# Retuned attention schedule: a third row-max unit per pair copied by the Scalar engine and folded by Pool, with new value-part positions and widths

A Trainium2 kernel in raw Bass, reviewed for correctness before it was run.

## The reference

~~~python
import numpy as np
import jax
import jax.numpy as jnp
def _softmax(x, axis=-1):
    return jax.nn.softmax(x, axis=axis)
def _gelu(x):
    return jax.nn.gelu(x, approximate=True)
def _silu(x):
    return jax.nn.silu(x)
def _sigmoid(x):
    return jax.nn.sigmoid(x)
def _layernorm(x, axis=-1, eps=1e-05):
    m = jnp.mean(x, axis=axis, keepdims=True)
    v = jnp.var(x, axis=axis, keepdims=True)
    return (x - m) / jnp.sqrt(v + eps)
def _scatter_add(tgt, idx, src, axis=0):
    return tgt.at[idx].add(src)
def _segment_sum(src, seg, n):
    return jax.ops.segment_sum(src, seg, n)
kernel_name = 'mk_prb_d1_jaxref_r4_6e888b'
def setup_inputs(seed: int=0):
    np.random.seed(seed)
    _w = jnp.asarray
    def _L0_attn_setup():
        import jax, jax.numpy as jnp
        import numpy as np
        D_MODEL = 256
        N_HEADS = 16
        HEAD_DIM = D_MODEL // N_HEADS
        BATCH = 2
        SEQ = 512
        def _alibi_bias(seq_len, n_heads, dtype):
            slopes = 1.0 / 2.0 ** (jnp.arange(n_heads, dtype=dtype) / n_heads)
            rel = jnp.arange(seq_len, dtype=dtype)[None, :] - jnp.arange(seq_len, dtype=dtype)[:, None]
            return slopes[:, None, None] * rel[None, :, :]
        key = jax.random.key(seed)
        ks = jax.random.split(key, 9)
        s = 0.02
        return {'x': jax.random.normal(ks[0], (BATCH, SEQ, D_MODEL), dtype=jnp.float32), 'Wq': jax.random.normal(ks[1], (D_MODEL, D_MODEL), dtype=jnp.float32) * s, 'bq': jnp.zeros((D_MODEL,), dtype=jnp.float32), 'Wk': jax.random.normal(ks[2], (D_MODEL, D_MODEL), dtype=jnp.float32) * s, 'bk': jnp.zeros((D_MODEL,), dtype=jnp.float32), 'Wv': jax.random.normal(ks[3], (D_MODEL, D_MODEL), dtype=jnp.float32) * s, 'bv': jnp.zeros((D_MODEL,), dtype=jnp.float32), 'Wo': jax.random.normal(ks[4], (D_MODEL, D_MODEL), dtype=jnp.float32) * s, 'bo': jnpp_zeros() if False else jnp.zeros((D_MODEL,), dtype=jnp.float32)}
    _L0_attn_in = _L0_attn_setup()
    def _L0_ffn_setup():
        import jax, jax.numpy as jnp
        import numpy as np
        B, T, C = (4, 512, 256)
        E = 8
        K = 2
        H = 352
        HS = 352 * 2
        key = jax.random.key(seed)
        k = jax.random.split(key, 8)
        s = 0.02
        return {'x': jax.random.normal(k[0], (B, T, C), jnp.float32), 'Wg': jax.random.normal(k[1], (C, E), jnp.float32) * s, 'W1': jax.random.normal(k[2], (E, C, H), jnp.float32) * s, 'W2': jax.random.normal(k[3], (E, C, H), jnp.float32) * s, 'W3': jax.random.normal(k[4], (E, H, C), jnp.float32) * s, 'Ws1': jax.random.normal(k[5], (C, HS), jnp.float32) * s, 'Ws2': jax.random.normal(k[6], (C, HS), jnp.float32) * s, 'Ws3': jax.random.normal(k[7], (HS, C), jnp.float32) * s}
    _L0_ffn_in = _L0_ffn_setup()
    _d = {'L0_attn_x': _L0_attn_in['x'], 'L0_attn_Wq': _L0_attn_in['Wq'], 'L0_attn_bq': _L0_attn_in['bq'], 'L0_attn_Wk': _L0_attn_in['Wk'], 'L0_attn_bk': _L0_attn_in['bk'], 'L0_attn_Wv': _L0_attn_in['Wv'], 'L0_attn_bv': _L0_attn_in['bv'], 'L0_attn_Wo': _L0_attn_in['Wo'], 'L0_attn_bo': _L0_attn_in['bo'], 'L0_ffn_Wg': _L0_ffn_in['Wg'], 'L0_ffn_W1': _L0_ffn_in['W1'], 'L0_ffn_W2': _L0_ffn_in['W2'], 'L0_ffn_W3': _L0_ffn_in['W3'], 'L0_ffn_Ws1': _L0_ffn_in['Ws1'], 'L0_ffn_Ws2': _L0_ffn_in['Ws2'], 'L0_ffn_Ws3': _L0_ffn_in['Ws3']}
    _x0 = _d['L0_attn_x']
    _d['L0_attn_x'] = jax.random.normal(jax.random.fold_in(jax.random.key(seed), 1), (8, 1024, 256), dtype=_x0.dtype)
    del _x0
    return _d
def reference(L0_attn_x, L0_attn_Wq, L0_attn_bq, L0_attn_Wk, L0_attn_bk, L0_attn_Wv, L0_attn_bv, L0_attn_Wo, L0_attn_bo, L0_ffn_Wg, L0_ffn_W1, L0_ffn_W2, L0_ffn_W3, L0_ffn_Ws1, L0_ffn_Ws2, L0_ffn_Ws3):
    def _L0_attn_ref(x, Wq, bq, Wk, bk, Wv, bv, Wo, bo):
        import jax, jax.numpy as jnp
        import numpy as np
        D_MODEL = 256
        N_HEADS = 16
        HEAD_DIM = D_MODEL // N_HEADS
        BATCH = 2
        SEQ = 512
        def _alibi_bias(seq_len, n_heads, dtype):
            slopes = 1.0 / 2.0 ** (jnp.arange(n_heads, dtype=dtype) / n_heads)
            rel = jnp.arange(seq_len, dtype=dtype)[None, :] - jnp.arange(seq_len, dtype=dtype)[:, None]
            return slopes[:, None, None] * rel[None, :, :]
        B, S, D = x.shape
        H, Hd = (N_HEADS, HEAD_DIM)
        scale = Hd ** (-0.5)
        Q = (x @ Wq + bq).reshape(B, S, H, Hd)
        K = (x @ Wk + bk).reshape(B, S, H, Hd)
        V = (x @ Wv + bv).reshape(B, S, H, Hd)
        scores = jnp.einsum('bqhd,bkhd->bhqk', Q, K) * scale
        scores = scores + _alibi_bias(S, H, x.dtype)[None]
        attn = jax.nn.softmax(scores, axis=-1)
        out = jnp.einsum('bhqk,bkhd->bqhd', attn, V).reshape(B, S, D)
        return out @ Wo + bo
    def _L0_ffn_ref(x, Wg, W1, W2, W3, Ws1, Ws2, Ws3):
        import jax, jax.numpy as jnp
        import numpy as np
        B, T, C = (4, 512, 256)
        E = 8
        K = 2
        H = 352
        HS = 352 * 2
        b, t, c = x.shape
        xf = x.reshape(-1, c)
        n = xf.shape[0]
        router = xf @ Wg
        top_logits, idx = jax.lax.top_k(router, K)
        probs = jax.nn.softmax(top_logits.astype(jnp.float32), axis=-1).astype(x.dtype)
        w = jnp.zeros((n, E), x.dtype).at[jnp.arange(n)[:, None], idx].add(probs)
        h = jax.nn.silu(jnp.einsum('tc,ech->eth', xf, W1)) * jnp.einsum('tc,ech->eth', xf, W2)
        y = jnp.einsum('eth,ehc,te->tc', h, W3, w)
        y = y.reshape(b, t, c)
        hs = jax.nn.silu(xf @ Ws1) * (xf @ Ws2)
        y = y + (hs @ Ws3).reshape(b, t, c)
        return y
    x = L0_attn_x
    xn = _layernorm(x, axis=-1)
    x = x + _L0_attn_ref(xn, L0_attn_Wq, L0_attn_bq, L0_attn_Wk, L0_attn_bk, L0_attn_Wv, L0_attn_bv, L0_attn_Wo, L0_attn_bo) + _L0_ffn_ref(xn, L0_ffn_Wg, L0_ffn_W1, L0_ffn_W2, L0_ffn_W3, L0_ffn_Ws1, L0_ffn_Ws2, L0_ffn_Ws3)
    return x
_drawn_inputs = setup_inputs
def setup_inputs(seed=0):
    import zlib
    import numpy as np
    out = dict(_drawn_inputs(seed))
    spreads = {'L0_attn_bq': (0.0, 2.0),
     'L0_attn_bk': (0.0, 2.0),
     'L0_attn_bv': (0.0, 0.392),
     'L0_attn_bo': (0.0, 0.1)}
    factors = {'L0_attn_Wq': 8.0,
     'L0_attn_Wk': 8.0,
     'L0_ffn_Wg': 4.662,
     'L0_ffn_W1': 4.072,
     'L0_ffn_W2': 4.033,
     'L0_ffn_W3': 4.029,
     'L0_ffn_Ws1': 3.24,
     'L0_ffn_Ws2': 3.211,
     'L0_ffn_Ws3': 3.213}
    for name, (base, spread) in spreads.items():
        noise = np.random.default_rng([zlib.crc32(name.encode()), seed]).standard_normal(out[name].shape)
        drawn = base * np.exp(spread * noise) if base else spread * noise
        out[name] = jnp.asarray(drawn.astype(out[name].dtype))
    for name, factor in factors.items():
        out[name] = (out[name] * factor).astype(out[name].dtype)
    return out
~~~

## The kernel before

This version passed the check below.

Parts that the change does not touch are left out, as marked.

~~~python
from contextlib import ExitStack
import numpy as np
import concourse.bass as bass
from concourse import mybir
F32 = mybir.dt.float32
F32R = mybir.dt.float32r
I32 = mybir.dt.int32
ALU = mybir.AluOpType
ACT = mybir.ActivationFunctionType
AX = mybir.AxisListType
P = 128
NB, S, D = 8, 1024, 256
N = NB * S
NH, HD = 16, 16
NE, HE = 8, 352
HC = ((0, 128), (128, 128), (256, 96))
GT = 512
NG = N // GT
NT = N // P
BT = 256
NBLK = (2 * N - NE) // BT + NE
NSLOT = NBLK * BT
NCMP = N // BT
NPAIR = NB * NH // 2
NUP = 3 * NBLK
RAW = 4 * HE + 3 * D
W2_AT, W3_AT = 2 * HE, 4 * HE
PIECES = ((0, W2_AT), (W2_AT, W3_AT), (W3_AT, RAW))
SX = 2 * D
SHARED = (((0, SX), (SX, 2 * SX), (2 * SX, 3 * SX)), ((0, SX), (SX, 2 * SX), (2 * SX, 3 * SX)),
          ((0, 4 * P), (4 * P, 6 * P), (6 * P, 10 * P)))
SHARED_LOADS = (3, 3, 7)
SCALE = float(HD) ** -0.5
EPS = 1e-5
FIRST = 5
PAIR_AT = (2, 6, 11, 13)
V_AT = 10
NPAD = 8
UNITS = (1, 5), (1, 3, 5, 7), (1, 2, 3, 5, 6, 7), (1, 3)
MAX_BANKS = (2, 3, 7)
FIRST_PAIR = "SuSuSuLSuSuLSuSuLSu", "SuSuSuPSuSuSuPSuSuTP", "SuSuSuPSuSuSuPSuSuP", "SuSuSuPSuSuSuPSuSuP"
PAIR = (
    "SuSuSuPSuSuSuPSuSuP",
    "SuSuSuPSuSuSuPSuSuT",
    "SuPSuSuSuPSuSuPSuSuP",
    "SuSuSuPSuSuSuPSuSuP",
)
TAIL = "SSSSSSSSP"
TAIL_AT = 8 * (NPAIR - 2) + 2
TAIL_BANKS = (0, 1, 2, 4, 5, 6, 7)
FIRST_WIDTHS = 352, 320, 352
WIDTHS = 416, 224, 384, 512, 448, 352, 320, 288, 224, 416, 256, 256
TAIL_WIDTHS = WIDTHS[0:3] + 3 * (2 * 512,), 4 * (2 * 512,), FIRST_WIDTHS
STREAM = 8 * 512
DOUBLE = (10, 14)
COPIED = (2, 10)
NC = len(COPIED)
FOLD_AT = 3
KMAX, KEXP = 52, 54
NPT = 8
SCAT_AT = 26
ROUTE_AT = (
    (1, 1), (2, 1), (2, 3), (3, 1), (4, 1), (5, 1), (6, 1), (7, 1), (7, 3), (8, 1), (9, 1), (9, 3), (9, 7),
    (10, 1), (10, 3), (10, 7), (11, 3), (11, 7), (12, 3), (12, 7), (13, 3), (13, 7), (14, 3), (15, 1), (16, 1),
    (16, 3), (16, 7), (17, 3), (18, 1), (19, 1), (20, 1), (21, 1), (21, 3), (22, 1), (22, 3), (23, 1), (23, 3))
SEMS = (
    "c_ident c_bor c_wq c_wk c_wv c_w c_ali c_one c_pad c_r x0 x1 x2 x3 xn0 xn1 xn2 qh0 qh1 ql0 ql1 vs0 vs1 op0 op1 op2 op3 md0 md1 mx0 mx1 "
    "vst osl osw osb ox0 ox1 zero wd xg0 xg1 sc0 sc1 wb0 wb1 wb2 xs0 xs1 xs2 xs3 yr0 yr1 xr0 xr1 oro ga0 ga1 ga2 ga3 res "
    "xt qkmm vmm mxmm smm pv obmm rtmm sct gmm up down sdn "
    "mxcp wsplh woh xh qkh vev exp acc1 rte rtc wsh sch sg hh yev och "
    "mxf wspll bq wol ob st ag ve norm xl qkl mxred m16 mtr orc odv rt rtw wslv scl hf hl ocl s1 gf fin "
    "mxl nhalf rstd lgc pad vcp onm ones zmem mng mnh mnl rg rtd rtm rtp rtb rts wslp xb ya"
).split()
def score_index(r, kc, hh, half):
    n = 32 * r + 4 * kc
    return n + 2 * hh + half if 8 * r + kc < TAIL_AT else n + 2 * half + hh
def score_bank(n):
    tail = n - 4 * TAIL_AT
    return n % 3 if tail < 0 else TAIL_BANKS[tail % 7]
def copied(n):
    return n >= 64 and n % 32 in COPIED
def copies(n):
    return 0 if n < 64 else (n - 64) // 32 * len(COPIED) + sum(u < n % 32 for u in COPIED)
def reduced(n):
    return n - copies(n)
class Turn:
    def __init__(self, e, sem):
        self.e, self.sem, self.seen = e, sem, {}
    def wait_ge(self, name, value):
        if value > self.seen.get(name, 0):
            self.seen[name] = value
            self.e.wait_ge(self.sem[name], value)
def value_parts():
    at = 0
    for r in range(NPAIR + 1):
        for width in (FIRST_WIDTHS * 3 if r == 0 else WIDTHS if r < NPAIR - 2 else TAIL_WIDTHS[r - NPAIR + 2]):
            yield at, at + width
            at += width
class Order:
    def run(self):
        self.parts = value_parts()
        self.begin()
        self.stats(0, 0)
        self.stats(0, 1)
        for half in range(2):
            self.norm(0, half)
        self.split_weights()
# ... lines 108 to 118 left out
        for g in range(NG):
            if g + 3 < NG:
                self.stats(g + 3, 0)
            if g + 2 < NG:
                self.norm(g + 2, 0)
            if 0 < g and g + 1 < NG:
                self.columns(g + 1)
            self.pad(g + 1)
            if g == 0:
                self.ones_rows()
            for o in range(8 if g < NG - 1 else 5):
                if o < 4:
                    self.project_qk(g, o)
                else:
                    self.project_v(g, o - 4)
                if o == 4 and g == 0:
                    self.columns(1)
                if o == 7 and g == 0:
                    self.output_bias()
                if o == 1 and g + 2 < NG:
                    self.norm(g + 2, 1)
                if o == 3 and g + 3 < NG:
                    self.stats(g + 3, 1)
                if o == 3:
                    self.store_qk(g)
                if g >= FIRST and o in UNITS[max(g - NG + 4, 0)]:
                    for i in range(2):
                        self.max_unit(n, MAX_BANKS[n % 3])
# ... lines 147 to 158 left out
            for r in range(4):
                if 0 <= g - PAIR_AT[r] < 2:
                    for i in range(2):
                        self.load_pair(r, 2 * (g - PAIR_AT[r]) + i)
        for s in range(8 * NPAIR):
            n = self.attention(s, n)
            if s % 8 == 0 and NPAIR - 5 <= s // 8 < NPAIR - 2:
                self.gather_weights(s // 8 - NPAIR + 5)
                self.load_slots(s // 8 - NPAIR + 5)
            if s == 8 * NPAIR - 8:
                self.load_slots(3)
            if s >= 8 * NPAIR - 8 and s % 8 in (2, 4, 6):
                self.split_block(0, s % 8 // 2 - 1)
        self.slot_columns(0)
        for s in range(8 * NPAIR, 8 * NPAIR + 2):
            n = self.attention(s, n)
        self.block_up(0, 0)
# ... lines 176 to 233 left out
                if g + 1 < NG:
                    self.scale_o(g + 1)
                if g + 2 < NG:
                    self.invert_sums(g + 2)
                    self.store_sums(g + 2)
                    self.load_rows(g + 2)
        self.end()
    def attention(self, s, n):
        r, kc = divmod(s, 8)
        if s % 2 == 0:
            i = last = 0
            for c in "PPP" if r == NPAIR else TAIL if s >= TAIL_AT else (PAIR if r else FIRST_PAIR)[kc // 2]:
                if c == "L":
                    last += 1
                    self.project_v(NG - 1, last)
                elif c == "S":
                    if s < TAIL_AT:
                        self.scores(r, kc + i // 4, i // 2 % 2, i % 2)
                    else:
                        self.scores(r, kc + i // 4, i % 2, i // 2 % 2)
                    i += 1
                elif c == "u":
                    if n < 32 * NPAIR:
                        self.max_unit(n)
                        n += 1
                elif c == "T":
                    if r + 1 < NPAIR:
                        self.max_rows(r + 1)
                else:
                    if s == TAIL_AT:
                        self.max_rows(r + 1)
                    self.values(*next(self.parts))
            if s == 0:
                self.finish_v(NG - 1)
                self.begin_heads()
            if kc == 0:
                self.next_pair(r)
            elif kc == 2:
                self.load_operands(r, 2)
                if r + 1 < NPAIR:
                    self.place_rows(r + 1)
                self.load_operands(r, 3)
        if r % 2 == 0 and r // 2 < NE and kc == 1:
            self.pack_expert(r // 2)
        if s % 2 and s // 2 < NBLK:
            self.clear_slots(s // 2, 32 * r + 4 * kc)
        g, half = divmod(r - SCAT_AT, 2)
        if 0 <= g < NG and kc % 2:
            self.scatter_rows(g, 4 * half + kc // 2, 32 * r + 4 * kc)
        if kc >= 3 and kc % 2 and r + 2 < NPAIR:
            self.lower(r + 2, kc // 2 - 1)
        if kc == 3 and half == 0 and 0 <= g + 1 < NG:
            self.load_group(g + 1)
        if r % 8 in (3, 5) and r < NPAIR - 8:
            if kc == 1:
                self.load_v(r // 8 + 1, r % 8 // 4)
            elif kc == 7:
                self.spread_v(r // 8 + 1, r % 8 // 4)
        if (r, kc) in ROUTE_AT:
            self.route(ROUTE_AT.index((r, kc)))
        return n
    def next_pair(self, r):
        if r >= 1:
            self.store_heads(r - 1)
        self.load_operands(r, 0)
        self.load_operands(r, 1)
    def load_operands(self, r, i):
        if 1 <= r and r + 3 < NPAIR:
            self.load_pair(r + 3, i)
    def begin(self): pass
    def stats(self, g, half): pass
    def split_weights(self): pass
    def norm(self, g, half): pass
    def columns(self, g): pass
    def split_wo(self): pass
    def pad(self, i): pass
    def ones_rows(self): pass
    def project_qk(self, g, o): pass
    def project_v(self, g, j): pass
    def output_bias(self): pass
    def store_qk(self, g): pass
    def finish_v(self, g): pass
    def max_unit(self, n, bank=None): pass
    def max_rows(self, r): pass
    def place_rows(self, r): pass
    def load_v(self, b, f): pass
    def spread_v(self, b, f): pass
    def load_pair(self, r, i): pass
    def begin_heads(self): pass
    def scores(self, r, kc, hh, half): pass
    def values(self, lo, hi): pass
    def store_heads(self, r): pass
    def load_sums(self, g): pass
    def invert_sums(self, g): pass
    def store_sums(self, g): pass
    def scale_o(self, g): pass
    def lower(self, r, i): pass
    def pack_expert(self, e): pass
    def clear_slots(self, b, n): pass
    def load_group(self, g): pass
    def scatter_rows(self, g, i, n): pass
    def route(self, i): pass
    def gather_weights(self, b): pass
# ... lines 337 to 375 left out
def build(nc, t, out):
    ctx = ExitStack()
    with ctx:
        sem = {n: ctx.enter_context(nc.semaphore("s_" + n)) for n in SEMS}
        def sbuf(stack, name, shape, dt=F32):
            return stack.enter_context(nc.sbuf_tensor(name, shape, dt))
        def dram(name, shape):
            return nc.dram_tensor(name, shape, F32).ap()
        ps = ctx.enter_context(nc.psum_tensor("ps", [P, 8, 512], F32))
# ... lines 385 to 392 left out
        Ys = dram("Ys", [NSLOT, D])
        OTd = dram("OTd", [NPAIR, P, GT])
        Sd = dram("Sd", [2, 16 * GT])
        Md = dram("Md", [2, 32 * P])
# ... lines 397 to 417 left out
        OPS = sbuf(ctx, "OPS", [P, 12 * S], F32R)
        QO = OPS[:, 0:4 * S].rearrange("p (k n) -> p k n", k=4)
        KO = OPS[:, 4 * S:8 * S].rearrange("p (k n) -> p k n", k=4)
        VB = sbuf(ctx, "VB", [P, 8 * S])
        vb = VB[:, :].rearrange("p (b c n) -> p b c n", b=2, c=8)
        A = ExitStack()
# ... lines 424 to 434 left out
        XH, XL = (sbuf(A, n, [P, 2, 2, GT], F32R) for n in ("XH", "XL"))
# ... lines 436 to 441 left out
        B = ExitStack()
# ... lines 443 to 461 left out
        B.close()
        mst = WB0[:, 2 * P:2 * P + 2 * NC * GT].bitcast(F32).rearrange("p (k s n) -> p k s n", k=2, s=NC)
        C = ExitStack()
        OH, OL = (sbuf(C, n, [P, 2, GT], F32R) for n in ("OH", "OL"))
# ... lines 466 to 468 left out
        WR = [sbuf(C, f"WR{i}c", [P, RAW]) for i in range(3)]
        WB = [sbuf(C, "WB0c", [P, 2 * RAW], F32R)]
# ... lines 471 to 473 left out
        CH = OPS[:, 8192:10240].rearrange("p (b c n) -> p b c n", b=2, c=2)
        CL = OPS[:, 10240:12288].rearrange("p (b c n) -> p b c n", b=2, c=2)
        HH = OPS[:, 0:4096].rearrange("p (s n) -> p s n", s=8)
        HL = OPS[:, 4096:8192].rearrange("p (s n) -> p s n", s=8)
# ... lines 478 to 509 left out
        def maxima_over(w):
            w.wait_ge("mxred", reduced(32 * NPAIR))
            w.wait_ge("mxcp", copies(32 * NPAIR))
        def attention_over(w):
            for k in range(2):
                w.wait_ge(f"ox{k}", 16 * NPAIR // 2)
            w.wait_ge("acc1", NPAIR)
            w.wait_ge("vcp", 2 * NB)
        class Tensor(Order):
# ... lines 519 to 522 left out
            def mm3(self, o, ks, start=True, stop=True):
                n = 3 * len(ks)
                i = 0
                for lh, ll, rh, rl in ks:
                    for l, r in ((ll, rh), (lh, rl), (lh, rh)):
                        last = self.mm(o, l, r, start and i == 0, stop and i == n - 1)
                        i += 1
                return last
# ... lines 531 to 542 left out
            def project_bank(self, i):
                g, o = divmod(i - 3, 8)
                if i >= 3 and o < 4:
                    self.w.wait_ge("qkh", 4 * g + o + 1)
                    self.w.wait_ge("qkl", 4 * g + o + 1)
# ... lines 548 to 589 left out
            def max_unit(self, n, bank=None):
# ... lines 591 to 597 left out
                self.mm(ps[:, bank, :], QO[h0:h0 + KMAX, k, i * P:(i + 1) * P],
                        KO[h0:h0 + KMAX, k, half * GT:(half + 1) * GT], True, True).then_inc(sem["mxmm"], 1)
            def scores(self, r, kc, hh, half):
                k, h0, n = r % 4, 64 * hh, score_index(r, kc, hh, half)
                tail = n - 4 * TAIL_AT
                self.w.wait_ge(f"op{k}", 256 * (r // 4 + 1))
# ... lines 604 to 613 left out
                else:
                    self.w.wait_ge("exp", n - 6)
                self.mm(ps[:, score_bank(n), :], KO[h0:h0 + KEXP, k, kc * P:(kc + 1) * P],
                        QO[h0:h0 + KEXP, k, half * GT:(half + 1) * GT], True, True).then_inc(sem["smm"], 1)
            def values(self, lo, hi):
                for x in range(lo // GT, (hi + GT - 1) // GT):
# ... lines 620 to 628 left out
                    for hh in range(2):
                        for half in range(2):
                            g4 = 2 * hh + half
                            done = self.mm(ps[32 * g4:32 * g4 + 32, 3, at],
                                           vb[:, b % 2, c, 32 * (2 * j + hh):32 * (2 * j + hh) + 32],
                                           pt(n + hh)[:, half * GT:(half + 1) * GT][:, at],
                                           c == 0 and at.start == 0, c == 7 and at.stop == GT)
                    if at.stop == GT:
                        done.then_inc(sem["pv"], 1)
            def route(self, i):
                if i != 15:
# ... lines 640 to 647 left out
            def slot_columns(self, b):
                k = b % 2
                self.w.wait_ge(f"xs{b % 4}", 16 * (b // 4 + 1))
                if b < 2:
                    self.w.wait_ge("exp", 32 * NPAIR)
                self.w.wait_ge("sch", b - 1)
                self.w.wait_ge("scl", b - 1)
# ... lines 655 to 661 left out
            def block_up(self, b, hc):
# ... lines 663 to 670 left out
                if n < 4:
                    self.w.wait_ge("exp", 32 * NPAIR)
                    self.w.wait_ge("acc1", NPAIR)
                    maxima_over(self.w)
                self.w.wait_ge("hf", n - 3)
# ... lines 676 to 755 left out
        class Scalar(Order):
# ... lines 757 to 788 left out
            def project_v(self, g, j):
# ... lines 790 to 795 left out
                self.e.copy(vs[:, k, j, :], ps[:, bank, 0:D + NE]).then_inc(sem["vev"], 1)
            def scores(self, r, kc, hh, half):
                m, n = 16 * r + 2 * kc + hh, score_index(r, kc, hh, half)
                if m % NPT >= NPT // 2:
                    for k in range(2):
# ... lines 801 to 821 left out
            def max_unit(self, n, bank=None):
# ... lines 823 to 827 left out
                self.w.wait_ge("mxmm", n + 1)
                self.e.copy(mst[:, r % 2, COPIED.index(u), :], ps[:, ring.bank("max", n), :]).then_inc(sem["mxcp"], 1)
            def split_block(self, b, i):
                if b > NBLK + 2 or b == 0:
# ... lines 832 to 835 left out
                if b in (1, 2):
                    self.w.wait_ge("acc1", NPAIR)
                    self.w.wait_ge("zero", 16 * NBLK)
                    self.w.wait_ge("wd", 80 * NE)
# ... lines 840 to 889 left out
        class Vector(Order):
# ... lines 891 to 920 left out
                self.w.wait_ge("woh", 1)
                e.tensor_tensor(WoL[:, :, :], Wost, WoH[:, :, :].bitcast(F32), ALU.subtract).then_inc(sem["wol"], 1)
            def output_bias(self):
                self.w.wait_ge("c_bor", 16)
                self.w.wait_ge("obmm", 1)
                self.e.tensor_tensor(bor[:, :], ps[:, 3, 0:D], bor[:, :], ALU.add).then_inc(sem["ob"], 1)
            def norm(self, g, half):
                k, n = g % 2, g % 3
                self.w.wait_ge("rstd", g + 1)
                self.w.wait_ge("xt", g - 2)
                self.w.wait_ge(f"xn{n}", 16 * (g // 3))
                for j in (2 * half, 2 * half + 1):
                    q = self.e.tensor_scalar(xn[:, n, j, :], xt[:, g % 4, j, :], mv[:, k, j, 0:1],
                                             rstd[:, k, j:j + 1], ALU.subtract, ALU.mult)
                q.then_inc(sem["norm"], 1)
            def columns(self, g):
                k = g % 2
                self.w.wait_ge("vmm", 4 * (g - 1))
                self.w.wait_ge("xh", g + 1)
                self.e.tensor_tensor(XL[:, k, :, :], ps[:, 0:2, :], XH[:, k, :, :].bitcast(F32),
                                     ALU.subtract).then_inc(sem["xl"], 1)
            def project_qk(self, g, o):
                k, bank = g % 2, 4 + (8 * g + o) % 3
                self.w.wait_ge("bq", 1)
                self.w.wait_ge(f"ql{k}", 16 * (g // 2))
                self.w.wait_ge("qkh", 4 * g + o + 1)
                self.e.scalar_tensor_tensor(qkL[:, k, o, :], ps[:, bank, :], bqk[:, o:o + 1],
                                            qkH[:, k, o, :].bitcast(F32), ALU.add, ALU.subtract
                                            ).then_inc(sem["qkl"], 1)
            def max_unit(self, n, bank=None):
                u = n % 32
                r, hh, i, half = unit(n)
                bank = ring.bank("max", n) if bank is None else bank
                if copied(n):
                    pass
                elif u // 2 not in DOUBLE or r < 2:
                    self.w.wait_ge("mxmm", n + 1)
                    self.e.reduce_max(mx[:, r % 2, hh, i, half:half + 1], ps[:, bank, :], AX.X).then_inc(sem["mxred"], 1)
                elif half:
                    self.w.wait_ge("mxmm", n + 1)
                    self.e.reduce_max(mx[:, r % 2, hh, i, :], ps[:, bank - 1:bank + 1, :], AX.X).then_inc(sem["mxred"], 2)
                if u == 1 and r > 2:
                    self.finish(r - 1)
                elif u == (FOLD_AT if r > 2 else 0) and r:
                    self.fold(r - 1)
                elif n == 32 * NPAIR - 1:
                    self.finish(r)
                    self.fold(r)
            def finish(self, r):
                hh, i, side = unit(32 * r + COPIED[0])[1:]
                last = unit(32 * r + COPIED[-1])[2]
                self.w.wait_ge("mxl", 9 * (r - 1))
                self.e.tensor_reduce(mx[:, r % 2, hh, i:last + 1:(last - i) // (NC - 1), side], mst[:, r % 2, :, 0:128],
                                     AX.X, ALU.max).then_inc(sem["mxf"], 1)
            def fold(self, r):
                self.w.wait_ge("mxred", reduced(32 * (r + 1)))
                self.w.wait_ge("mxf", r - 1)
                self.w.wait_ge("mnl", r - 1)
                self.e.tensor_reduce(m16[:, r % 2, :, :], mx[:, r % 2, :, :, :], AX.X, ALU.max).then_inc(sem["m16"], 1)
            def max_rows(self, r):
                self.w.wait_ge("mnl", r + 1)
                self.w.wait_ge(f"md{r % 2}", 16 * (r // 2))
                self.e.transpose(mT[:, r % 2, :], mneg[:, r % 2, :, :, :].rearrange("p h l i -> p (h l i)")
                                 ).then_inc(sem["mtr"], 1)
            def route(self, i):
                e, w = self.e, self.w
                by = {n: rt[n][:, :, :] for n in rt}
                if i == 0:
                    projections_over(w)
                    e.tensor_reduce(rs["m1"][:, :], Lg[:, :, :], AX.X, ALU.max).then_inc(sem["rt"], 1)
                elif i == 1:
                    w.wait_ge("rt", 1)
                    e.tensor_tensor(by["eq"], Lg[:, :, :], over_experts(rs["m1"][:, :]), ALU.is_equal
                                    ).then_inc(sem["rt"], 1)
                elif i == 3:
                    w.wait_ge("rg", 1)
                    e.tensor_reduce(rs["r"][:, :], by["t"], AX.X, ALU.max).then_inc(sem["rt"], 1)
                elif i == 4:
                    w.wait_ge("rt", 3)
                    e.tensor_tensor(by["o1"], by["t"], over_experts(rs["r"][:, :]), ALU.is_equal
                                    ).then_inc(sem["rt"], 1)
                elif i == 5:
                    w.wait_ge("rt", 4)
                    e.scalar_tensor_tensor(by["pa"], by["o1"], -3.0e38, Lg[:, :, :], ALU.mult, ALU.add
                                           ).then_inc(sem["rt"], 1)
                elif i == 6:
                    w.wait_ge("rt", 5)
                    e.tensor_reduce(rs["m2"][:, :], by["pa"], AX.X, ALU.max).then_inc(sem["rt"], 1)
                elif i == 7:
                    w.wait_ge("rt", 6)
                    e.tensor_tensor(by["eq"], by["pa"], over_experts(rs["m2"][:, :]), ALU.is_equal
                                    ).then_inc(sem["rt"], 1)
                elif i == 9:
                    w.wait_ge("rg", 2)
                    e.tensor_reduce(rs["r"][:, :], by["t"], AX.X, ALU.max).then_inc(sem["rt"], 1)
                elif i == 10:
                    w.wait_ge("rt", 8)
                    e.tensor_tensor(by["o2"], by["t"], over_experts(rs["r"][:, :]), ALU.is_equal
                                    ).then_inc(sem["rt"], 1)
                elif i == 13:
                    w.wait_ge("rg", 3)
                    e.reciprocal(prob[:, 0, :], rs["r"][:, :]).then_inc(sem["rt"], 1)
                elif i == 23:
# ... lines 1024 to 1057 left out
            def split_block(self, b, i):
# ... lines 1059 to 1067 left out
                self.w.wait_ge("wsh", 3 * b + i + 1)
                if b == NBLK + 2 and i == 2:
                    hi = 8 * P
                    self.e.tensor_tensor(wt[64:P, RAW + hi:RAW + hi + D], WR[b % 3][64:P, hi:hi + D],
# ... lines 1072 to 1155 left out
        class Pool(Order):
# ... lines 1157 to 1167 left out
                    self.e.dma_start(KO[64 * i + 50:64 * i + 54, :, :].bitcast(F32).rearrange("l k n -> l (k n)"),
                                     Oned[0:4, :]).then_inc(sem["c_pad"], 16)
            def stats(self, g, half):
                if half:
                    k = g % 2
                    self.w.wait_ge("nhalf", 1)
                    self.w.wait_ge("ve", g + 1)
                    self.e.tensor_tensor(rstd[:, k, :], veps[:, k, :], nhalf[:, :], ALU.pow).then_inc(sem["rstd"], 1)
            def pad(self, i):
                if i >= NPAD:
                    return
                self.w.wait_ge("rstd", min(i + 2, NG))
                self.e.memset(vb.rearrange("p b c (h d) -> p (b c) h d", d=32)[:, 2 * i:2 * i + 2, :, HD:32], 1.0
                              ).then_inc(sem["pad"], 1)
            def finish_v(self, g):
                e, k = self.e, g % 2
                self.w.wait_ge("vev", 4 * g + 4)
                e.tensor_copy(Lg[:, 4 * g:4 * g + 4, :], vs[:, k, :, D:D + NE]).then_inc(sem["lgc"], 1)
            def load_v(self, b, f):
                i = 2 * b + f
                self.w.wait_ge("vcp", i)
                self.w.wait_ge(f"vs{f}", 16 * (b + 1))
                self.e.dma_start(vst[:, :, :], v_rows[b, f]).then_inc(sem["vst"], 16)
            def spread_v(self, b, f):
                i = 2 * b + f
                self.w.wait_ge("pad", NPAD)
                self.w.wait_ge("pv", 64 * (b - 1))
                self.w.wait_ge("vst", 16 * (i + 1))
                self.e.tensor_copy(vb[:, b % 2, 4 * f:4 * f + 4, :].rearrange("p c (h d) -> p c h d", d=32)[:, :, :, 0:HD],
                                   vst[:, :, :].rearrange("p c (h d) -> p c h d", d=HD)).then_inc(sem["vcp"], 1)
            def begin_heads(self):
                e = self.e
                projections_over(self.w)
                e.dma_start(tri[:, :], t["c_tri"]).then_inc(sem["c_r"], 16)
                e.dma_start(crow[:, :], t["c_row"]).then_inc(sem["c_r"], 16)
                e.memset(onesm[:, :], 1.0).then_inc(sem["onm"], 1)
                e.memset(zero[:, :], 0.0).then_inc(sem["zmem"], 1)
            def max_unit(self, n, bank=None):
                r, u = divmod(n, 32)
                if u == 31 and r < 2 or n == 32 * NPAIR - 1:
                    self.negate(r)
                elif u == FOLD_AT and r > 2:
                    self.negate(r - 1)
            def larger(self, a, b, done):
                e = self.e
                e.tensor_tensor(a, a, b, ALU.subtract).then_inc(sem["mxl"], 1)
                self.w.wait_ge("mxl", done + 1)
                e.tensor_scalar(a, a, 0.0, None, ALU.max).then_inc(sem["mxl"], 1)
                self.w.wait_ge("mxl", done + 2)
                e.tensor_tensor(a, a, b, ALU.add).then_inc(sem["mxl"], 1)
            def lower(self, r, i):
                m, done = mst[:, r % 2, :, :], 9 * (r - 2) + 3 * i
                if i < NC:
                    self.w.wait_ge("mxcp", copies(32 * r) + i + 1)
                    self.larger(m[:, i, 0:256], m[:, i, 256:512], done)
                else:
                    self.w.wait_ge("mxl", done)
                    self.larger(m[:, :, 0:128], m[:, :, 128:256], done)
            def negate(self, r):
                e, k2 = self.e, r % 2
                self.w.wait_ge("m16", r + 1)
                e.tensor_scalar(m16[:, k2, :, :], m16[:, k2, :, :], -1.0, None, ALU.mult).then_inc(sem["mng"], 1)
                self.w.wait_ge("mtr", r - 1)
                self.w.wait_ge("mng", r + 1)
                e.tensor_copy(mneg[:, k2, :, 0, :].bitcast(F32R), m16[:, k2, :, :]).then_inc(sem["mnh"], 1)
                self.w.wait_ge("mnh", r + 1)
                e.tensor_tensor(mneg[:, k2, :, 1, :], m16[:, k2, :, :], mneg[:, k2, :, 0, :], ALU.subtract
                                ).then_inc(sem["mnl"], 1)
            def pack_expert(self, x):
                e = self.e
                w1, w2, w3 = t["W1"][x], t["W2"][x], t["W3"][x]
                d = Wd[x * P:(x + 1) * P, :]
                e.dma_start(d[:, 0:W2_AT].rearrange("p (c n) -> p c n", c=2), rows(w1)).then_inc(sem["wd"], 16)
                e.dma_start(d[:, W2_AT:W3_AT].rearrange("p (c n) -> p c n", c=2), rows(w2)).then_inc(sem["wd"], 16)
                e.dma_start(d[:, W3_AT:W3_AT + 2 * D].rearrange("p (c n) -> p c n", c=2), rows(w3[0:2 * P, :])
                            ).then_inc(sem["wd"], 16)
                e.dma_start(d[0:96, W3_AT + 2 * D:RAW], w3[2 * P:HE, :]).then_inc(sem["wd"], 16)
                self.w.wait_ge("zmem", 1)
                e.dma_start(d[96:P, W3_AT + 2 * D:RAW], zero[0:32, :]).then_inc(sem["wd"], 16)
            def route(self, i):
                e, w = self.e, self.w
                by = {n: rt[n][:, :, :] for n in rt}
                if i == 0:
                    w.wait_ge("c_r", 32)
                    w.wait_ge("onm", 1)
                    e.tensor_copy(oner[:, :], onesm[:, :]).then_inc(sem["ones"], 1)
                    e.tensor_copy(trir[:, :], tri[:, :]).then_inc(sem["ones"], 1)
                elif i in (2, 8):
                    w.wait_ge("rt", 2 if i == 2 else 7)
                    e.tensor_tensor(by["t"], by["eq"], over_tiles(crow[:, 0:8]), ALU.mult).then_inc(sem["rg"], 1)
                if i == 8:
                    e.tensor_tensor(rs["s"][:, :], rs["m2"][:, :], rs["m1"][:, :], ALU.subtract).then_inc(sem["rtd"], 1)
                elif i == 11:
                    w.wait_ge("rt", 9)
                    e.tensor_tensor(tkn[:, :, :], by["o1"], by["o2"], ALU.add).then_inc(sem["rtm"], 1)
                elif i == 12:
                    w.wait_ge("rte", 1)
                    e.tensor_scalar(rs["r"][:, :], rs["s"][:, :], 1.0, None, ALU.add).then_inc(sem["rg"], 1)
                elif i == 14:
                    w.wait_ge("rt", 10)
                    e.tensor_tensor(prob[:, 1, :], rs["s"][:, :], prob[:, 0, :], ALU.mult).then_inc(sem["rtp"], 1)
                elif i == 16:
                    w.wait_ge("rtc", 2)
# ... lines 1271 to 1299 left out
                elif i == 36:
                    w.wait_ge("rt", 17)
                    e.tensor_copy(slot[:, 1, :], rs["m2"][:, :]).then_inc(sem["rts"], 1)
            def add_shifted(self, level, n, a, b, done):
                e, sh = self.e, 1 << level
                if level % 2:
                    a, b = b, a
                self.w.wait_ge("rg", done + 2 * level)
                e.tensor_copy(b[:, 0:sh], a[:, 0:sh]).then_inc(sem["rg"], 1)
                e.tensor_tensor(b[:, sh:n], a[:, sh:n], a[:, 0:n - sh], ALU.add).then_inc(sem["rg"], 1)
# ... lines 1310 to 1330 left out
            def gather_weights(self, b):
# ... lines 1332 to 1340 left out
                else:
                    self.w.wait_ge("wslp", b - 2)
                    self.w.wait_ge("wslv", 2 * (b - 2))
                    w1, w2, w3, x, done = t["Ws1"], t["Ws2"], t["Ws3"], b - NBLK, sem[f"wb{k}"]
                    parts = ((0, 2 * D, D, w1), (SX, 2 * D, D, w2)) if x < 2 else (
                        (0, 2 * P, P, w1), (2 * P, 2 * P, P, w2), (4 * P, 2 * P, 64, w1), (4 * P + 64, 2 * P, 64, w2))
                    for i, (at, size, width, w) in enumerate(parts):
                        c0 = x * D if i < 2 else 5 * P
                        lo = at if i < 2 else 4 * P
                        self.e.dma_start(WR[k][:, lo:lo + size].rearrange("p (c n) -> p c n", c=2)
                                         [:, :, at - lo:at - lo + width], rows(w[:, c0:c0 + width])).then_inc(done, 16)
                    if x < 2:
                        self.e.dma_start(WR[k][:, 2 * SX:3 * SX].rearrange("p (c n) -> p c n", c=2),
                                         rows(w3[x * D:(x + 1) * D, :])).then_inc(done, 16)
                    else:
                        self.e.dma_start(WR[k][:, 6 * P:8 * P], w3[4 * P:5 * P, :]).then_inc(done, 16)
                        for i in range(2):
                            self.e.dma_start(WR[k][64 * i:64 * i + 64, 8 * P:10 * P], w3[5 * P:5 * P + 64, :]
                                             ).then_inc(done, 16)
            def split_block(self, b, i):
                if b > NBLK + 2 or i != 0:
# ... lines 1362 to 1393 left out
        class Sync(Order):
# ... lines 1395 to 1431 left out
            def load_pair(self, r, i):
                b, j = divmod(r, NH // 2)
                k = r % 4
                done = sem[f"op{k}"]
                self.w.wait_ge("c_pad", 64)
                self.w.wait_ge("c_ali", 16)
# ... lines 1438 to 1443 left out
                for n in (0, 1) if i % 2 == 0 else (2,):
                    for h in range(2):
                        c, p0 = divmod(o + 32 * j + HD * h, P)
                        self.e.dma_start(dst[64 * h + 16 * n:64 * h + 16 * n + 16, k, :].bitcast(F32)
                                         .rearrange("p (g n) -> p g n", g=2),
                                         parts[n][2 * b:2 * b + 2, p0:p0 + HD, c, :].rearrange("g p n -> p g n")
                                         ).then_inc(done, 16)
                if i % 2:
                    for h in range(2):
                        self.e.dma_start(dst[64 * h + 48 + 2 * al:64 * h + 50 + 2 * al, k, :].bitcast(F32),
                                         Alid[al, 2 * j + h, :, :]).then_inc(done, 16)
            def max_rows(self, r):
                self.w.wait_ge("mtr", r + 1)
# ... lines 1457 to 1503 left out
            def load_res(self, g):
                self.w.wait_ge("acc1", NPAIR)
                self.w.wait_ge("ya", g)
                self.e.dma_start(xres, x_v[g]).then_inc(sem["res"], 16)
# ... lines 1508 to 1535 left out
def constants():
# ... lines 1537 to 1543 left out
    row = np.tile(row[None, :], (P, 1))
    row[:, -1] = np.arange(P)
    return {"c_ident": np.eye(P, dtype=np.float32), "c_one": np.ones((4, 4 * S), np.float32), "c_alibi": alibi, "c_tri": tri, "c_row": row}
_NAMES = {"L0_attn_x": "x", "L0_attn_Wq": "Wq", "L0_attn_bq": "bq", "L0_attn_Wk": "Wk", "L0_attn_bk": "bk",
# ... lines 1548 to 1550 left out
def kernel(**inputs):
# ... lines 1552 to 1557 left out
    for short, a in named.items():
        arrays[f"in_{short}"] = a
        t[short] = nc.dram_tensor(f"in_{short}", a.shape, mybir.dt.from_np(a.dtype), kind="ExternalInput").ap()
    out = nc.dram_tensor("out_0", (NB, S, D), F32, kind="ExternalOutput").ap()
# ... lines 1562 to 1565 left out
~~~

## The change

The change takes more row-max reduction work off the Vector engine. Per head pair, three score banks (units 2, 10 and 18) instead of two are copied to SBUF by the Scalar engine and folded pairwise by Pool; Vector then finishes them with one short reduction. The extra fold step moves to the first chunk of the following pair, and the semaphore counts are written in terms of `NC`. The slots and widths of the value matmuls are rebalanced to match, and one of the two double-bank reductions becomes two single ones.

~~~diff
--- before.py
+++ after.py
@@ -39,22 +39,22 @@
 UNITS = (1, 5), (1, 3, 5, 7), (1, 2, 3, 5, 6, 7), (1, 3)
 MAX_BANKS = (2, 3, 7)
 FIRST_PAIR = "SuSuSuLSuSuLSuSuLSu", "SuSuSuPSuSuSuPSuSuTP", "SuSuSuPSuSuSuPSuSuP", "SuSuSuPSuSuSuPSuSuP"
 PAIR = (
-    "SuSuSuPSuSuSuPSuSuP",
+    "SuSuSuPSuSuPSuSuSuP",
     "SuSuSuPSuSuSuPSuSuT",
-    "SuPSuSuSuPSuSuPSuSuP",
-    "SuSuSuPSuSuSuPSuSuP",
+    "SuPSuSuPSuSuSuPSuSu",
+    "SuPSuSuPSuSuSuPSuSuP",
 )
 TAIL = "SSSSSSSSP"
 TAIL_AT = 8 * (NPAIR - 2) + 2
 TAIL_BANKS = (0, 1, 2, 4, 5, 6, 7)
 FIRST_WIDTHS = 352, 320, 352
-WIDTHS = 416, 224, 384, 512, 448, 352, 320, 288, 224, 416, 256, 256
+WIDTHS = 256, 256, 512, 512, 480, 224, 384, 384, 224, 256, 384, 224
 TAIL_WIDTHS = WIDTHS[0:3] + 3 * (2 * 512,), 4 * (2 * 512,), FIRST_WIDTHS
 STREAM = 8 * 512
-DOUBLE = (10, 14)
-COPIED = (2, 10)
+DOUBLE = (10,)
+COPIED = (2, 10, 18)
 NC = len(COPIED)
 FOLD_AT = 3
 KMAX, KEXP = 52, 54
 NPT = 8
@@ -281,8 +281,10 @@
         if 0 <= g < NG and kc % 2:
             self.scatter_rows(g, 4 * half + kc // 2, 32 * r + 4 * kc)
         if kc >= 3 and kc % 2 and r + 2 < NPAIR:
             self.lower(r + 2, kc // 2 - 1)
+        elif kc == 0 and 1 <= r < NPAIR - 1:
+            self.lower(r + 1, NC)
         if kc == 3 and half == 0 and 0 <= g + 1 < NG:
             self.load_group(g + 1)
         if r % 8 in (3, 5) and r < NPAIR - 8:
             if kc == 1:
@@ -968,9 +970,9 @@
                     self.fold(r)
             def finish(self, r):
                 hh, i, side = unit(32 * r + COPIED[0])[1:]
                 last = unit(32 * r + COPIED[-1])[2]
-                self.w.wait_ge("mxl", 9 * (r - 1))
+                self.w.wait_ge("mxl", 3 * (NC + 1) * (r - 1))
                 self.e.tensor_reduce(mx[:, r % 2, hh, i:last + 1:(last - i) // (NC - 1), side], mst[:, r % 2, :, 0:128],
                                      AX.X, ALU.max).then_inc(sem["mxf"], 1)
             def fold(self, r):
                 self.w.wait_ge("mxred", reduced(32 * (r + 1)))
@@ -1215,9 +1217,9 @@
                 e.tensor_scalar(a, a, 0.0, None, ALU.max).then_inc(sem["mxl"], 1)
                 self.w.wait_ge("mxl", done + 2)
                 e.tensor_tensor(a, a, b, ALU.add).then_inc(sem["mxl"], 1)
             def lower(self, r, i):
-                m, done = mst[:, r % 2, :, :], 9 * (r - 2) + 3 * i
+                m, done = mst[:, r % 2, :, :], 3 * (NC + 1) * (r - 2) + 3 * i
                 if i < NC:
                     self.w.wait_ge("mxcp", copies(32 * r) + i + 1)
                     self.larger(m[:, i, 0:256], m[:, i, 256:512], done)
                 else:
~~~

## The check

The check is the build for the chip, then a run in the instruction-level simulator with its race detector on. The run must end, and the outputs must be finite and agree with the reference within bounds. The ways it can end:

A. it passes
B. a data race: two accesses to the same memory (SBUF, PSUM or DRAM) that nothing orders, a PSUM bank conflict among them
C. a semaphore race: a wait that different increments can meet, or an increment or clear that is not ordered with a wait and can change what the wait sees
D. deadlock or hang: instructions wait on each other for ever, whether the build finds the cycle, the simulator stops, or the run times out
E. NaN or inf turns up in an output or on the way
F. wrong values: finite, but they differ from the reference by more than the check allows
G. a read of memory that was never written or still holds another tile's data, or an access out of bounds
H. the build refuses the kernel: no space, an operand or instruction that the hardware rules do not allow, or a check of the builder such as low-precision accumulation
I. the chip stops the program with an error

## The review, before the run

**Unit positions.** `UNITS` emits 32 + 8 + 12 + 4 = 56 max units before attention. Every `FIRST_PAIR` and `PAIR` string holds eight `u`, so pair r' issues units 56+32r' to 87+32r'. Its kc=0 string covers units 24..31 of pair r'+1. The later strings cover u 0..23 of pair r'+2. Copies u=2, 10 and 18 fall in the strings at kc=2, 4 and 6, ahead of `lower(r + 2, 0..2)` at kc=3, 5 and 7.

**`mxl` counts.** Each pair gives 3·(NC+1) = 12 increments. `lower(r, NC)` starts at 12(r-2)+9 and ends at 12(r-1), which is what `finish(r)` waits for. The totals agree.

**Order on Pool, steady state.** `lower(r'+1, NC)` is issued after the kc=0 string of pair r'. `finish(r'+1)` comes at u=1 and `negate(r'+1)` at u=`FOLD_AT`, both in the kc=2 string. Pool therefore issues the fold before it blocks on `m16`. This is safe.

**Order on Pool, last pair.** This is the special case `n == 32 * NPAIR - 1`, or n=2047. Pair 62 starts at n = 56+32·62 = 2040, so 2047 is the last `u` of its kc=0 string (s=496, still below `TAIL_AT`=498).
- Vector, at that unit, runs `self.finish(r)` and then `self.fold(r)` with r=63. `finish(63)` waits for `mxl` >= 12·62 = 744.
- Pool, at the same unit, runs `self.negate(r)`, whose first line is `self.w.wait_ge("m16", r + 1)`, so it waits for 64. The 64th `m16` increment is `fold(63)`, which sits behind `finish(63)` on Vector.
- Pool has by then issued `lower(63, 0..2)` in pair 61, which brings `mxl` to 12·61+9 = 741. The last three increments belong to `lower(63, NC)`.
- That call is `elif kc == 0 and 1 <= r < NPAIR - 1: self.lower(r + 1, NC)`. It stands after the string loop of the same `attention(496)` call, so it follows `negate(63)` in Pool's program.

Pool waits for Vector's fold, Vector waits for `mxl` 744, and the increments from 741 to 744 are behind Pool's own wait. `Turn` skips neither wait: the last `m16` value seen was 63 and the last `mxl` value Vector waited for was 732. The old version finished `lower(63, 2)` at kc=7 of pair 61, before this unit, so its special case was sound.

**Value parts.** New `WIDTHS` sum to 4096. The `P` counts are 3+2+3+4 = 12, matching 12 widths. Cumulative sums by string are 1024, 2016, 3008 and 4096. The stream enters a pair 1024 columns behind. The eight `pt` tiles hold four chunks:
- kc 2 and 3 need kc 6 and 7 of the previous pair, finished in string 0.
- kc 5 needs kc 1, finished by the first `P` of string 2.
- kc 7 needs kc 3, finished by the first `P` of string 3.

None of these makes a cycle.

**`mst` reuse.** It is double-buffered by r%2. `finish(r-2)` comes one pair of units before the copies of pair r. The Scalar wait that orders them is left out, and nothing in the change alters it. The larger view ends at column 256+3072 = 3328, which fits if `WB0` has 2·RAW = 4352 columns.

**`finish` slice.** Its step is `(last - i) // (NC - 1)`. If `unit` orders heads as `scores` does, units 2, 10 and 18 share hh and side, with i = 0, 2, 4 and step 2. If hh were outermost the step would be zero and the build would refuse it. `unit` is not shown; the spacing of 8 favours the first layout.

**`mxred`.** `reduced` and `copies` follow `COPIED`, and the remaining double reduction still adds 2. Numerics are unchanged in kind: subtract, clamp, add.

**Least trust:** the end-of-stream branch in Pool's `max_unit` against the new kc=0 `lower` call.

Chances: A 4%, B 4%, C 1%, D 84%, E 1%, F 2%, G 1%, H 3%, I 0%.

Forecast: D.

## The result

The version deadlocked.

~~~text
DeadlockException: Deadlock detected!
simulate(): machine quiescent with 11 timeline(s) still parked — deadlock:
  core 0 I-13499: parked on SemWait { wait: SyncWait { sync_type: semaphore, id: 130, ant_name: Some("s_mx1"), wait_mode: sem_ge_imm, wait_value: Some(1024), wait_reg: None }, receive_overhead_ns: 12 }
  core 0 I-26564: parked on SemWait { wait: SyncWait { sync_type: semaphore, id: 215, ant_name: Some("s_mxl"), wait_mode: sem_ge_imm, wait_value: Some(744), wait_reg: None }, receive_overhead_ns: 7 }
  core 0 I-26566: parked on DeviceAcquire { device: Engine { engine: DVE, component: WAIT_STAGE }, role: OTHER, parts: DeviceParts { mask: 65535, mode: 0 } }
  core 0 I-34581: parked on SemWait { wait: SyncWait { sync_type: semaphore, id: 164, ant_name: Some("s_smm"), wait_mode: sem_ge_imm, wait_value: Some(2017), wait_reg: None }, receive_overhead_ns: 8 }
  core 0 I-34583: parked on DeviceAcquire { device: Engine { engine: Activation, component: WAIT_STAGE }, role: OTHER, parts: DeviceParts { mask: 65535, mode: 0 } }
  core 0 I-34585: parked on DeviceAcquire { device: Engine { engine: Activation, component: WAIT_STAGE }, role: OTHER, parts: DeviceParts { mask: 65535, mode: 0 } }
  core 0 I-34587: parked on DeviceAcquire { device: Engine { engine: Activation, component: WAIT_STAGE }, role: OTHER, parts: DeviceParts { mask: 65535, mode: 0 } }
  core 0 I-34589: parked on DeviceAcquire { device: Engine { engine: Activation, component: WAIT_STAGE }, role: OTHER, parts: DeviceParts { mask: 65535, mode: 0 } }
  core 0 I-39532: parked on SemWait { wait: SyncWait { sync_type: semaphore, id: 201, ant_name: Some("s_m16"), wait_mode: sem_ge_imm, wait_value: Some(64), wait_reg: None }, receive_overhead_ns: 35 }
  core 0 I-39534: parked on DeviceAcquire { device: Engine { engine: Pool, component: WAIT_STAGE }, role: OTHER, parts: DeviceParts { mask: 65535, mode: 0 } }
  core 0 I-42373: parked on SemWait { wait: SyncWait { sync_type: semaphore, id: 202, ant_name: Some("s_mtr"), wait_mode: sem_ge_imm, wait_value: Some(64), wait_reg: None }, receive_overhead_ns: 0 }
  Core 0: DVE waits for PL, PL waits for DVE.
  Core 0: DVE is stuck at I-26564 (TensorReduce, kernel.py:975): s_mxl (Sem215) is 741 and must be >= 744. PL I-39539 (TensorTensor, kernel.py:1215) would add 1, but comes 4 instructions after I-39532, where PL is stuck; 2 more instructions would add to it.
[cut]
~~~

## The repair

A later version passed the same check. Against the failing version:

~~~diff
--- before.py
+++ after.py
@@ -234,18 +234,20 @@
                 if g + 1 < NG:
                     self.scale_o(g + 1)
                 if g + 2 < NG:
                     self.invert_sums(g + 2)
                     self.store_sums(g + 2)
                     self.load_rows(g + 2)
         self.end()
     def attention(self, s, n):
         r, kc = divmod(s, 8)
+        if kc == 0 and 1 <= r < NPAIR - 1:
+            self.lower(r + 1, NC)
         if s % 2 == 0:
             i = last = 0
             for c in "PPP" if r == NPAIR else TAIL if s >= TAIL_AT else (PAIR if r else FIRST_PAIR)[kc // 2]:
                 if c == "L":
                     last += 1
                     self.project_v(NG - 1, last)
                 elif c == "S":
                     if s < TAIL_AT:
                         self.scores(r, kc + i // 4, i // 2 % 2, i % 2)
@@ -276,20 +278,18 @@
         if r % 2 == 0 and r // 2 < NE and kc == 1:
             self.pack_expert(r // 2)
         if s % 2 and s // 2 < NBLK:
             self.clear_slots(s // 2, 32 * r + 4 * kc)
         g, half = divmod(r - SCAT_AT, 2)
         if 0 <= g < NG and kc % 2:
             self.scatter_rows(g, 4 * half + kc // 2, 32 * r + 4 * kc)
         if kc >= 3 and kc % 2 and r + 2 < NPAIR:
             self.lower(r + 2, kc // 2 - 1)
-        elif kc == 0 and 1 <= r < NPAIR - 1:
-            self.lower(r + 1, NC)
         if kc == 3 and half == 0 and 0 <= g + 1 < NG:
             self.load_group(g + 1)
         if r % 8 in (3, 5) and r < NPAIR - 8:
             if kc == 1:
                 self.load_v(r // 8 + 1, r % 8 // 4)
             elif kc == 7:
                 self.spread_v(r // 8 + 1, r % 8 // 4)
         if (r, kc) in ROUTE_AT:
             self.route(ROUTE_AT.index((r, kc)))
~~~

## Which parts matter

Each of these was run through the same check:

- only the part of the repair at lines 243 to 243 (from `if s % 2 == 0:`) of the failing version: failed with a data race ("RaceCondition: Single-core race (core 0) / READ(WB0) without proper synchronization with prior op WRITE(WB0) which is Pool instruction #87, but this READ is only synchronized with Pool instructions through #86. / Prior Instruction I-36784 :  PL TensorTensor wait:S[s_mxl]>=11 out=[dt.float32@WB0_set+256:[[4352, 128], [512, 3], [1, 128]]] in=[dt.float32@WB0_set+256:[[4352, 128], [512, 3], [1, 128]], dt.float32@WB0_set+384:[[4352, 128], [512, 3], [1, 128]]] op=AluOpType.add  update:S[s_mxl]++1")
- only the part of the repair at lines 285 to 286 (from `elif kc == 0 and 1 <= r < NPAIR - 1:`) of the failing version: deadlocked, as before

## Why

**Cause.** The faulty lines are the new branch in `attention`, after the string loop: `elif kc == 0 and 1 <= r < NPAIR - 1:` / `self.lower(r + 1, NC)`. With `COPIED = (2, 10, 18)` a pair needs NC+1 = 4 fold steps, and the slots kc = 3, 5 and 7 hold only three. The fourth step was placed in kc = 0 of the next pair, behind that call's max units. This is harmless for every pair but the last.

**Code order at the end.** 56 units are issued before attention, then 32 in each of pairs 0 to 61. The kc = 0 string of pair 62 (s = 496) therefore issues units 2040 to 2047, and 2047 is the last unit of all.
- Vector, at unit 2047, takes `elif n == 32 * NPAIR - 1` and runs `self.finish(r)`, then `self.fold(r)`, with r = 63.
- Pool, at the same unit, runs `self.negate(r)`, which begins with `self.w.wait_ge("m16", r + 1)`, that is 64.
- Later in Pool's program, after the loop of the same call, comes `lower(63, NC)`.

**Who waits for whom.** `finish(63)` waits for `mxl` >= 3·4·62 = 744. Each complete pair gives 12, and `lower(63, 0..2)` in pair 61 gives 9, so `mxl` stands at 12·61 + 9 = 741. The missing three belong to `lower(63, NC)`, behind `negate(63)`. `negate(63)` waits for the 64th `m16`, which `fold(63)` raises behind `finish(63)` on Vector.

The tool prints this cycle: "s_mxl (Sem215) is 741 and must be >= 744", and Pool is parked on `s_m16` with value 64. The Pool instruction it names is at kernel.py:1215, the subtract of `larger`; "2 more instructions would add to it" are that function's other two.

The parked wait on `s_mtr` for 64 fits Sync's `max_rows(63)`, which needs a transpose that follows `negate(63)`. The `s_smm` and `s_mx1` waits look like further consequences; their code is left out.

The old version did not have the cycle. It needed 9·62 = 558, and `lower(63, 2)` at kc = 7 of pair 61 supplied the last three before unit 2047.

**Repair.** It moves the call to the top of `attention`, before the string. Pool now issues `lower(63, NC)` before `negate(63)`. Its wait for `mxl` 741 is met by Pool's own earlier steps, so nothing in it depends on `finish(63)`. This cures the order; no wait is weakened.

**Parts.** The inserted and the deleted lines form one move, and both are needed.
- Insertion alone runs the step twice per pair. The printed write waits for `mxl` >= 11, which only `lower(2, NC)` does (done = 9). The tool then reports a read ordered only through the instruction before that write. The second call's subtract fits: `Turn` has already seen 9 and adds no wait, so nothing orders it after the first call's add. The reading instruction is not printed, so this is inferred. This run stopped at the fold of pair 2 and does not test the end of the stream.
- Deletion alone leaves no fourth step and deadlocked. By the counts it should stop already at `finish(2)`, with 9 against 12; its output is not printed.

The repair leaves the strings, `WIDTHS`, `DOUBLE`, `COPIED` and the `3 * (NC + 1)` counts alone, and the repaired version passed with them.

## On a chip

The same hang is to be expected on a chip, though no chip run is shown. The code puts each of two engines' waits ahead of the increment the other needs; the Trainium skill's page on debugging hangs lists an unsatisfiable set of semaphore waits among the causes, and its TensorE page says that the Vector and GpSimd queues are strict FIFO.

## The review in hindsight

The forecast was right, and the review named the cycle with the numbers the tool later printed: `mxl` 741 against 744 and `m16` 64.

The deciding step was to treat the last pair apart from the steady state. It found that "2047 is the last `u` of its kc=0 string", and that the new call "stands after the string loop of the same `attention(496)` call, so it follows `negate(63)` in Pool's program". It then checked that `Turn` skips neither wait, and that the old version had finished its folds before that unit.

The places it left open did not fail. The `finish` slice and the `mst` reuse are in the repaired version unchanged, and that version passed. The race run's operand, with `[4352, 128]` and `[512, 3]` on `WB0`, agrees with the review's sizes for the larger `mst` view. No real flaw shows in the argument.

## What to carry to other kernels

When a step moves to another point of a software-pipelined schedule, write out each engine's program order for the first and last trips as well as a middle one, above all where a special branch pulls work forward. Matching totals of increments and waits do not show that the increments can be issued: here `mxl` would have reached exactly 744, but its last three increments stood behind a wait that needed them. A step that moves must leave its old place as well, for the run with both calls in place failed with a data race.
